# Edge sort carries two packed fp16 values per edge instead of four: target offset, source tag, buffer layout and the wide-span path

A Trainium2 kernel in raw Bass, reviewed for correctness before it was run.

## The reference

~~~python
import numpy as np
import jax
import jax.numpy as jnp
def _softmax(x, axis=-1):
    return jax.nn.softmax(x, axis=axis)
def _gelu(x):
    return jax.nn.gelu(x, approximate=True)
def _silu(x):
    return jax.nn.silu(x)
def _sigmoid(x):
    return jax.nn.sigmoid(x)
def _layernorm(x, axis=-1, eps=1e-05):
    m = jnp.mean(x, axis=axis, keepdims=True)
    v = jnp.var(x, axis=axis, keepdims=True)
    return (x - m) / jnp.sqrt(v + eps)
def _scatter_add(tgt, idx, src, axis=0):
    return tgt.at[idx].add(src)
def _segment_sum(src, seg, n):
    return jax.ops.segment_sum(src, seg, n)
kernel_name = 'mk_gnn_resnorm_d1_gnn_r8_f53b0b'
def setup_inputs(seed: int=0):
    np.random.seed(seed)
    _w = jnp.asarray
    def _rec_inputs():
        import jax
        import jax.numpy as jnp
        _gk = jax.random.key(seed)
        x = -0.0001006 + 1 * jax.random.normal(jax.random.fold_in(_gk, 1), (6250, 96), jnp.float32)
        src = jax.random.randint(jax.random.fold_in(_gk, 2), (200000,), 0, 6250, jnp.int32)
        dst = jnp.minimum((6250 * jax.random.uniform(jax.random.fold_in(_gk, 3), (200000,)) ** 2.0).astype(jnp.int32), 49999)
        _o = jnp.argsort(dst, stable=True)
        src = src[_o]
        dst = dst[_o]
        return (x, src, dst)
    x, src, dst = _rec_inputs()
    def _L0_gnn_setup():
        import jax, jax.numpy as jnp
        import numpy as np
        N_NODES = 6250
        N_EDGES = 100000
        D_MODEL = 96
        HEADS = 4
        key = jax.random.key(seed)
        ks = jax.random.split(key, 6)
        scale = 1.0 / np.sqrt(D_MODEL)
        return {'embeds': jax.random.normal(ks[0], (N_NODES, D_MODEL), dtype=jnp.float32), 'qW': jax.random.normal(ks[1], (D_MODEL, D_MODEL), dtype=jnp.float32) * scale, 'kW': jax.random.normal(ks[2], (D_MODEL, D_MODEL), dtype=jnp.float32) * scale, 'vW': jax.random.normal(ks[3], (D_MODEL, D_MODEL), dtype=jnp.float32) * scale, 'rows': jax.random.randint(ks[4], (N_EDGES,), 0, N_NODES, dtype=jnp.int32), 'cols': jax.random.randint(ks[5], (N_EDGES,), 0, N_NODES, dtype=jnp.int32)}
    _L0_gnn_all = _L0_gnn_setup()
    _L0_gnn_in = {k: v for k, v in _L0_gnn_all.items() if k in ('qW', 'kW', 'vW')}
    del _L0_gnn_all
    return {'x': x, 'src': src, 'dst': dst, 'L0_gnn_qW': _L0_gnn_in['qW'], 'L0_gnn_kW': _L0_gnn_in['kW'], 'L0_gnn_vW': _L0_gnn_in['vW']}
def reference(x, src, dst, L0_gnn_qW, L0_gnn_kW, L0_gnn_vW):
    import jax
    import jax.numpy as jnp
    def _L0_gnn_ref(embeds, qW, kW, vW, rows, cols):
        import jax, jax.numpy as jnp
        import numpy as np
        N_NODES = 6250
        N_EDGES = 100000
        D_MODEL = 96
        HEADS = 4
        nvar, d = embeds.shape
        dh = d // HEADS
        e = rows.shape[0]
        q = (embeds[rows] @ qW).reshape(e, HEADS, dh)
        k = (embeds[cols] @ kW).reshape(e, HEADS, dh)
        v = (embeds[cols] @ vW).reshape(e, HEADS, dh)
        scores = jnp.clip(jnp.einsum('ehd,ehd->eh', q, k), -10.0, 10.0)
        exp_s = jnp.exp(scores)
        norms = jax.ops.segment_sum(exp_s, rows, num_segments=nvar)[rows]
        w = exp_s / (norms + 1e-08)
        res = jax.ops.segment_sum(w[:, :, None] * v, rows, num_segments=nvar).reshape(nvar, d)
        return embeds + res
    x = _layernorm(x + _L0_gnn_ref(x, L0_gnn_qW, L0_gnn_kW, L0_gnn_vW, src, dst), axis=-1)
    return x
_drawn_inputs = setup_inputs
def setup_inputs(seed=0):
    import zlib
    import numpy as np
    out = dict(_drawn_inputs(seed))
    spreads = {}
    factors = {}
    for name, (base, spread) in spreads.items():
        noise = np.random.default_rng([zlib.crc32(name.encode()), seed]).standard_normal(out[name].shape)
        drawn = base * np.exp(spread * noise) if base else spread * noise
        out[name] = jnp.asarray(drawn.astype(out[name].dtype))
    for name, factor in factors.items():
        out[name] = (out[name] * factor).astype(out[name].dtype)
    return out
~~~

## The kernel before

This version passed the check below.

Parts that the change does not touch are left out, as marked.

~~~python
from contextlib import ExitStack
import concourse.bass as bass
from concourse import mybir
ALU = mybir.AluOpType
ACT = mybir.ActivationFunctionType
AX = mybir.AxisListType
F32 = mybir.dt.float32
BF16 = mybir.dt.bfloat16
F16 = mybir.dt.float16
I32 = mybir.dt.int32
U32 = mybir.dt.uint32
P = 128
HEADS = 4
CLIP = 10.0
EPS_W = 1e-8
EPS_LN = 1e-5
COLS = 14
QUAD = 2
RUN = 4
RB = 4
NCH = RB * RUN
HC = 2
KPART = 4
TSLOT = 4
WROW = 196
TAG = 192
BLK = 4
PAIR = 2
CH = BLK * PAIR
SBI = 8
HOTS = 4
HOTF = 8
MSGS = 4
LQ = 3
LA = 7
GSEM = 2
PSEM = 4
HI, LO = 7, 8
HG = 16
PB = 1
UP = 64
RUN_BITS, P_BITS = 2, 7
FAR = 1 << 20
def gnn_program(nc, x, src, dst, wq, wk, wv, out):
    N, D = x.shape
    E = src.shape[0]
    DH = D // HEADS
    NT = -(-N // P)
    NB = NT + 1
    FULL_NT = N // P
    NREST = N - FULL_NT * P
    NTAB = (NT + 1) * P
    EIT = COLS * P
    ITERS = -(-E // EIT)
    EDGE_ROWS = 96
    EREST = E - (ITERS - 1) * EIT
    NG = ITERS
    NQ = NG // QUAD
    HB = COLS // HC
    GH = QUAD * HB
    KPARTS = NCH // KPART
    RUNS = RB * P
    MOST_RUNS = (E + (RUN - 1) * NT * NG) // RUN
    NPAIR = -(-(MOST_RUNS // P + NT) // PAIR)
    NBLK = NPAIR * PAIR
    FULL = MOST_RUNS // P
    NBATCH = NG // HG
    PIECES = NBATCH // PB
    HROWS = HI * HG
    TT = UP + NB
    JS = -(-NPAIR // SBI)
    PER_J = SBI * PAIR
    HALF_J = PER_J // 2
    ALIGN = 4
    FRONT = LA * PAIR
    assert all((FRONT + HALF_J - lag * PAIR) % ALIGN == 0 for lag in (LQ, LA)) and HALF_J % ALIGN == 0
    SORTED = NBLK * P
    AW = D + HEADS
    NV = 4
    TW = (NV - 1) * NCH
    TI = FULL_NT // TSLOT
    assert TI % 2 == 0
    HALF = TSLOT // 2
    XRING = 3
    CLEAR_STEPS = 10
    CLEARS = 4
    assert ITERS <= P and NG % (2 * QUAD) == 0 and NT == FULL_NT + 1 and FULL_NT % TSLOT == 0
    assert COLS * P + (RUN - 1) * NB <= RUNS * RUN <= 2048 and SORTED < FAR and NBLK < 2048
    assert RUN == 1 << RUN_BITS and P == 1 << P_BITS and NCH == KPARTS * KPART and EDGE_ROWS < ITERS - 1
    assert NG == HG * NBATCH and NBATCH % PB == 0 and NB <= HI * LO and HROWS <= P and TT <= P and NT <= CLEARS * (TI + 1)
    assert FULL + NT <= NBLK and FULL <= 512 and PIECES == 7 and TI == 12 and COLS * P <= 2048
    CUTS = (0, 15, 29, 41, NT)
    CHUNKS = list(zip(CUTS, CUTS[1:]))
    DIVIDED = (2, 3)
    kv3 = nc.dram_tensor("kv3_table", (NTAB, 3 * 2 * D), BF16).ap()
    rows_dram = nc.dram_tensor("sorted_rows", (SORTED, RUN * WROW), F32).ap()
    local_dram = nc.dram_tensor("sorted_local", (2, QUAD * NCH, P), F16).ap()
    with ExitStack() as ctx:
        def sb(name, shape, dt):
            return ctx.enter_context(nc.sbuf_tensor(name, shape, dt))
        def sem(name):
            return ctx.enter_context(nc.semaphore(name))
        def sems(name, n):
            return [sem(f"{name}{i}") for i in range(n)]
        ident_f = sb("ident_f", [P, P], F32)
        before_f = sb("before_f", [P, P], F32)
        ones_f = sb("ones_f", [P, P], F32)
        ident_b = sb("ident_b", [P, P], BF16)
        ident_h = sb("ident_h", [P, P], F16)
        below_h = sb("below_h", [P, P], F16)
        below2_h = sb("below2_h", [P, 2, UP], F16)
        ones_h = sb("ones_h", [P, 8], F16)
        one_row = sb("one_row", [P, NG], F32)
        node_col = sb("node_col", [P, 1], F32)
        far_col = sb("far_col", [P, 1], F32)
        node_row = sb("node_row", [P, P, HC], F16)
        node1_row = sb("node1_row", [P, P, CH], BF16)
        tile_row = sb("tile_row", [P, NB, HC], F16)
        ch_row = sb("ch_row", [P, NCH, HC], F16)
        run_row = sb("run_row", [P, RUNS], F16)
        blk_row = sb("blk_row", [P, NBLK], F16)
        pad_rows = sb("pad_rows", [P, RUN * WROW], F32)
        q3 = sb("q3", [P, NB, 3, D], BF16)
        acc = sb("acc", [P, NB, AW], F32)
        cols_work = sb("cols_work", [P, 6, NG * COLS // 2], F32)
        def columns(n):
            return cols_work[:, n, :].bitcast(F16).rearrange("p (g c) -> p g c", c=COLS)
        src_tile, src_tag, dst_hi, dst_lo, dst_local, inner = (columns(n) for n in range(6))
        x_all = cols_work[:].rearrange("p a b -> p (a b)")[:, 0:NT * D].rearrange("p (t d) -> p t d", t=NT)
        run0 = sb("run0", [P, NG], F32)
        slot0 = sb("slot0", [P, NG], F16)
        step3 = sb("step3", [P, NG, 3], BF16)
        base_i = sb("base_i", [1, NG], I32)
        tile_i = sb("tile_i", [1, FRONT + (JS + 1) * PER_J + 2], I32)
        start_i = sb("start_i", [1, JS * PER_J], I32)
        flag_i = sb("flag_i", [1, 1], I32)
        WORK = 28360
        work = sb("work", [P, WORK], F32)
        top = [0]
        def share(at, shape, dt):
            n = 1
            for d in shape:
                n *= d
            words = -(-n // 2) if dt in (BF16, F16) else n
            assert at + words <= WORK, (at, words)
            top[0] = max(top[0], at + words)
            v = work[:, at:at + words]
            v = v if dt == F32 else v.bitcast(dt)
# ... lines 149 to 152 left out
            return v.rearrange(f"p ({names}) -> p {names}",
                               **{f"d{i}": d for i, d in enumerate(shape)}), at + words
        payload, at = share(0, [2, QUAD, NCH, WROW], F32)
        far_rows, at = share(at, [NCH // 2, 2, 3, D], BF16)
        brow, at = share(at, [2, QUAD, NCH * P], F16)
        MOVE_END = at
        edge_i, at = share(0, [EIT], I32)
# ... lines 160 to 162 left out
        col_i, at = share(at, [NG, COLS], I32)
        dcol_i, EDGES_END = share(at, [NG, COLS], I32)
        at = max(EDGES_END, MOVE_END)
        in_row, n = share(at, [RB, P], BF16)
        of_row, _ = share(n, [RB, P], BF16)
        high_hot, n = share(at, [2, PB, HI, HG * COLS], F16)
        low_hot, n = share(n, [2, PB, LO, HG * COLS], F16)
        found, n = share(n, [NBATCH, LO, HG], F16)
        spread_h, m = share(n - NBATCH * LO * HG // 2, [LO, 2, UP], F16)
        found_end = max(n, m)
        hits, at = share(at, [1, QUAD, HB, NB, HC], F16)
        masked, at = share(at, [GH, NB, HC], F16)
        oneh, at = share(at, [GH, P, HC], F16)
        onej, at = share(at, [GH, NCH, HC], F16)
        vals, at = share(at, [GH, NV, NCH, HC], F16)
        ONEHOTS_END = at
        x_in, _ = share(at, [XRING, TSLOT, D], F32)
        picked, at = share(at, [2, NCH * P], F16)
        stair, at = share(at, [2, RUNS], BF16)
        xT, xT_end = share(at, [2, TSLOT, P], F32)
        window, at = share(at, [QUAD, 2, 3, D], BF16)
        sorted_v, at = share(at, [8, QUAD, TW], F32)
        at = max(at, xT_end)
        local_v, at = share(at, [P], F16)
        local_rows, at = share(at, [P], F16)
        place_now, at = share(at, [2, QUAD, RB], F32)
        dst_now, at = share(at, [NCH], F32)
        dst_part, at = share(at, [NCH], F32)
        place_now, dst_now = place_now.bitcast(U32), dst_now.bitcast(U32)
        slot_f, at = share(at, [GH * HC], F32)
        x_i, at = share(at, [GH * HC], I32)
        part_i, at = share(at, [GH * HC], I32)
        low_i, at = share(at, [GH * HC], I32)
        high_i, at = share(at, [GH * HC], I32)
        part_h, at = share(at, [GH, HC], F16)
        ch_h, at = share(at, [GH, HC], F16)
        assert found_end <= ONEHOTS_END
        high_row, at = share(at, [HI, HG * COLS], F16)
        place_i, at = share(at, [3], I32)
        in_col, at = share(at, [1], F32)
        of_col, at = share(at, [1], F32)
# ... lines 204 to 253 left out
        def ps(name, words):
            return ctx.enter_context(nc.psum_tensor(name, [P, words], F32))
# ... lines 256 to 362 left out
        NCONST = 44
        RANK_STEPS = 9
# ... lines 365 to 429 left out
        TARGETS_AT = {2: (0, 1), 3: (2, 3)}
        BASES_AT = 3
        PIECES_AT = {4: (0, 1), 5: (2, 3), 6: (4, 5), 7: (6,)}
        def turn_cols(n):
            return min(4, COLS - 4 * n)
        def columns_of(held, n):
            return held[:, :, 4 * n:4 * n + turn_cols(n)].rearrange("p i k -> p k i")
        def turned_edges(n):
            return turn_in[n % 2][:, 0:turn_cols(n) * ITERS].rearrange("p (k i) -> p k i", k=turn_cols(n))
        STAT_INV = 1
        STAT_MEAN, STAT_VAR = (2, 3, 5, 7), (4, 6, 8, 9)
        n = [hi - lo for lo, hi in CHUNKS]
        SQUARES = (n[0], n[0] + n[1], n[0] + n[1] + 1 + n[2], NT + 2)
        ROOTS = (n[0] + n[1] + 1, n[0] + n[1] + n[2] + 2, NT + 3, NT + 4)
# ... lines 444 to 449 left out
        def _(pool):
# ... lines 451 to 496 left out
            pool.memset(stair, 0.0).then_inc(consts, 1)
            pool.memset(local_v, 0.0).then_inc(consts, 1)
            pool.memset(inner, 0.0).then_inc(consts, 1)
            pool.memset(tile_i[:, 0:FRONT], 0).then_inc(later_consts, 1)
            pool.iota(tile_i[:, FRONT + FULL:FRONT + FULL + NT], [[1, NT]], base=0, channel_multiplier=0
# ... lines 502 to 519 left out
            pool.wait_ge(tails_out, 16 * NT)
            pool.memset(payload[:, :, :, :, TAG + 1:WROW].rearrange("p o u c w -> p (o u c) w"), 0.0).then_inc(pads_made, 1)
            pool.wait_ge(pads_made, 2)
            last_place = pool.to_reg(SORTED - 1)
            last_row = pool.to_reg(NTAB - 1)
            def filled(u, at_c):
                for part in range(KPARTS):
                    group_done(pool, pay_made[part], u, at_c)
                group_done(pool, tag_kept, u, at_c)
            def scatter(u, at_c, p):
                group_done(pool, place_made, u, at_c)
                pool.sem_inc(pool_turn, 1)
                for b in range(RB):
                    pool.indirect_dma_start(
                        out=rows_dram, out_offset=bass.IndirectOffsetOnAxis(ap=place_now[:, p, u, b:b + 1], axis=0),
                        in_=payload[:, p, u, b * RUN:(b + 1) * RUN, :].rearrange("p k w -> p (k w)"), in_offset=None,
                        bounds_check=last_place, oob_is_err=False).then_inc(scattered[p][u], 16)
            def fast(c, p):
                at_c = counts(pool, c, G2, 1)
                for u in range(QUAD):
                    filled(u, at_c)
                    scatter(u, at_c, p)
            SLOW = 6
            FAR_COLS = NCH // 2
            def slow(c, p):
                at_c, at = counts(pool, c, G2, 1), pool.snap(c & 7)
                for u in range(QUAD):
                    made = [pool.snap(c * (QUAD * SLOW) + (u * SLOW + n)) for n in range(1, SLOW + 1)]
                    gathered = [pool.snap(c * (QUAD * NCH * 16) + (u * 2 + n) * (FAR_COLS * 16)) for n in (1, 2)]
                    filled(u, at_c)
                    here = sorted_v[:, bass.ds(at, 1), u, :].rearrange("p o w -> p (o w)")
                    pool.sem_inc(pool_turn, 1)
                    pool.tensor_tensor(dst_part, here[:, NCH:2 * NCH], here[:, 2 * NCH:3 * NCH], ALU.add
                                       ).then_inc(slow_step, 1)
                    pool.wait_ge(slow_step, made[0])
                    pool.sem_inc(pool_turn, 1)
                    pool.tensor_copy(dst_now, dst_part).then_inc(slow_step, 1)
                    pool.wait_ge(slow_step, made[1])
                    pool.sem_inc(pool_turn, 1)
                    for part in range(2):
                        for k in range(FAR_COLS):
                            col = part * FAR_COLS + k
                            pool.indirect_dma_start(
                                out=far_rows[:, k].rearrange("p x a b -> p (x a b)"), out_offset=None,
                                in_=kv3, in_offset=bass.IndirectOffsetOnAxis(ap=dst_now[:, col:col + 1], axis=0),
                                bounds_check=last_row, oob_is_err=False).then_inc(fetched, 16)
                        to = payload[:, p, u, part * FAR_COLS:(part + 1) * FAR_COLS, 0:2 * D].rearrange("p c (x d) -> p c x d", x=2)
                        pool.wait_ge(fetched, gathered[part])
                        pool.tensor_tensor(to, far_rows[:, :, :, 0], far_rows[:, :, :, 1], ALU.add
                                           ).then_inc(slow_step, 1)
                        pool.wait_ge(slow_step, made[2 * part + 2])
                        pool.tensor_tensor(to, to, far_rows[:, :, :, 2], ALU.add).then_inc(slow_step, 1)
                        pool.wait_ge(slow_step, made[2 * part + 3])
                        pool.sem_inc(pool_turn, 1)
                    scatter(u, at_c, p)
            with pool.If(over == 0):
                with pool.Fori(0, NQ // 2) as i:
                    for p in range(2):
                        fast(pool.snap(i * 2 + p), p)
            with pool.Else():
                with pool.Fori(0, NQ // 2) as i:
                    for p in range(2):
                        slow(pool.snap(i * 2 + p), p)
            def weigh(j, drain=False):
                at_j = counts(pool, j, P2, 1 - P2)
                for s in range(SBI):
                    if at := lagged(s, 4, j, drain):
# ... lines 587 to 589 left out
                        pool.tensor_tensor(
                            now[:, :, 0:D].rearrange("p c (h f) -> p c h f", h=HEADS),
                            blk[:, k, :, :, D:2 * D].rearrange("p m c (h f) -> p (m c) h f", h=HEADS),
                            now[:, :, D:AW].unsqueeze(3).to_broadcast([P, CH, HEADS, DH]),
                            ALU.mult).then_inc(msg_made[k % PSEM], 1)
            second_phase(pool, weigh)
            pool.wait_ge(stat_made, STAT_INV)
# ... lines 597 to 599 left out
        def _(sp):
# ... lines 601 to 608 left out
            rows_of_x(0)
            for flat, held in ((src, edge_i), (dst, dest_i)):
                sp.dma_start(held[0:EDGE_ROWS, :], flat[0:EDGE_ROWS * EIT].rearrange("(i e) -> i e", e=EIT)
                             ).then_inc(edges_in, 16)
            for n, w in enumerate((wk, wv, wq)):
                sp.dma_start(weights[0:D, n * D:(n + 1) * D], w).then_inc(loads, 16)
            sp.wait_ge(dve_step, 2)
# ... lines 616 to 714 left out
        def _(act):
            def turned_x(t):
# ... lines 717 to 719 left out
                if t >= 2:
                    act.wait_ge(proj_made, 2 * (t - 1))
                act.activation(xT[0:D, t % 2, 0:n, 0:rows], xT_ps[t % 2][:, 0:n, 0:rows], ACT.Copy).then_inc(xT_kept, 1)
            def high(t):
                if t >= 2:
# ... lines 725 to 730 left out
            def mid(t):
                act.wait_ge(rest_made, 2 * t + 2)
                act.activation(parts3[:, t % 2, :, :, 1], rest[:, t % 2], ACT.Copy).then_inc(mid_made, 1)
            def keep_q(t):
                act.wait_ge(low_made, t + 1)
                act.activation(q3[:, t * TSLOT:(t + 1) * TSLOT], parts3[:, t % 2, :, 2], ACT.Copy).then_inc(q_kept, 1)
            turned_x(0)
            turned_x(1)
            for t in range(TI + 1):
# ... lines 740 to 745 left out
                for n in TARGETS_AT.get(t, ()):
                    act.wait_ge(turned_dst, n + 1)
                    act.activation(columns_of(dcol_i, n), turned_edges(n), ACT.Copy).then_inc(kept_dst, 1)
                if t + 2 <= TI:
                    turned_x(t + 2)
            act.wait_ge(proj_made, 2 * TI + 1)
            act.activation(last3[0:NREST, :, 0], proj_ps[0][0:NREST, 0], ACT.Copy).then_inc(high_made, 1)
            keep_q(TI - 1)
            act.wait_ge(rest_made, 2 * TI + 1)
            act.activation(last3[0:NREST, :, 1], rest[0:NREST, TI % 2, 0], ACT.Copy).then_inc(mid_made, 1)
            act.wait_ge(low_made, TI + 1)
            act.wait_ge(consts, NCONST)
            act.activation(q3[0:NREST, FULL_NT], last3[0:NREST, 2], ACT.Copy).then_inc(q_kept, 1)
            def emit(a, b, c, p=None):
                if c is not None:
                    p = parity(c, p)
                    done_c = counts(act, c, G2, 1)
                    at_c = bass.ds(low_bits(act, c, 7), 1)
                def rows(u):
                    moved_out(act, u, c, p)
                    act.activation(payload[:, p, u, :, TAG], sorted_v[:, at_c, u, 0:NCH].rearrange("p o w -> p (o w)"),
                                   ACT.Copy).then_inc(tag_kept[u % GSEM], 1)
                    for part in range(KPARTS):
                        group_done(act, kv_made[part], u, done_c)
                        act.activation(payload[:, p, u, KPART * part:KPART * (part + 1), 0:2 * D].rearrange("p (b k) w -> p b k w", b=2),
                                       kv_ps[part % 2], ACT.Copy).then_inc(pay_made[part][u % GSEM], 1)
                if b is not None:
                    b1 = plus(act, b, 1)
                    act.wait_ge(sort_made, b1)
                    if not zero(b):
                        act.wait_ge(local_turned, b)
                    act.activation(local_v[:, 0:QUAD * NCH].rearrange("p (u j) -> p u j", u=QUAD), sort_ps[:, :, TW:TW + NCH], ACT.Copy)
                    act.activation(sorted_v[:, bass.ds(low_bits(act, b, 7), 1)].rearrange("p o u w -> p (o u) w"),
                                   sort_ps[:, :, 0:TW], ACT.Copy).then_inc(values_kept, 1)
                if b is not None:
                    if not zero(b):
                        act.wait_ge(local_out, times(act, b, 16))
                    act.wait_ge(local_turned, b1)
                    act.activation(local_rows[0:QUAD * NCH, :], turned_v[0:QUAD * NCH], ACT.Copy).then_inc(local_rows_made, 1)
                if c is not None:
                    rows(0)
                    rows(1)
            first_phase(act, emit)
            all_moved(act)
            def attend(j, drain=False):
                at_j = counts(act, j, P2, -P2)
                loaded = counts(act, j, 16 * PAIR, 16 * PAIR)
                for s in range(SBI):
                    if at := lagged(s, 0, j, drain):
                        k, back = at
                        act.wait_ge(blk_in[k], loaded[16 * PAIR])
                        act.activation(tags[:, k, :].rearrange("p (m c) -> p m c", m=PAIR), blk[:, k, :, :, TAG],
                                       ACT.Copy).then_inc(tag_made[k % PSEM], 1)
                    if at := lagged(s, 4, j, drain):
                        k, back = at
# ... lines 801 to 804 left out
                    if at := lagged(s, 2, j, drain):
                        k, back = at
                        pair_done(act, turned_made, k, back, at_j)
                        ring_free(act, q_made, k, back, at_j, 2)
                        act.activation(hot_T[:, k % 2], turned[k % 2], ACT.Copy).then_inc(hotT_made[k % PSEM], 1)
                        pair_done(act, hot_made, k, back, at_j)
                        ring_free(act, sum_made, k, back, at_j, HOTF)
                        act.activation(hot_f[:, k % HOTF], hot[:, k % HOTS].rearrange("p n c -> p c n"), ACT.Copy
                                       ).then_inc(hotf_made[k % PSEM], 1)
            second_phase(act, attend)
# ... lines 815 to 833 left out
        def _(pe):
            IDENT_F = 11
# ... lines 836 to 844 left out
            def project(t):
                pe.wait_ge(xT_kept, t + 1)
                for h in range(2):
# ... lines 848 to 852 left out
                    mm.then_inc(proj_made, 1)
            def turn_edges(n, held, done):
                for k in range(turn_cols(n)):
                    at = 4 * n + k
# ... lines 857 to 937 left out
            def emit(a, b, c, p=None):
# ... lines 939 to 944 left out
                def kv(u):
# ... lines 946 to 957 left out
                    for k in range(NCH):
# ... lines 959 to 970 left out
                        if k % KPART == KPART - 1:
                            mm.then_inc(kv_made[part][u % GSEM], 1)
                def turn_places():
                    pe.wait_ge(values_kept, b1)
                    pe.transpose(turned_v, local_v, ident_h[:]).then_inc(local_turned, 1)
                def sort(u):
                    pe.wait_ge(oneh_made[u], b1)
                    if u == 0:
                        pe.wait_ge(vals_made, times(pe, b, NV, NV))
                        if not zero(b):
                            pe.wait_ge(local_rows_made, b)
# ... lines 982 to 1047 left out
        def _(dve):
# ... lines 1049 to 1074 left out
            of_run = [stair[last, n].rearrange("p (b i) -> p b i", b=RB) for n in range(2)]
            link(dve.tensor_scalar(of_run[1], in_row[last], in_col[last], None, ALU.mult))
            link(dve.scalar_tensor_tensor(of_run[0], of_row[last], of_col[last], of_run[1], ALU.mult, ALU.add))
            link(dve.tensor_copy(of_run[1], of_run[0]))
            link(dve.tensor_scalar(place_i[:, 1:2], place_i[:, 0:1], float(-(-2048 // HG)), None, ALU.mult))
            link(dve.tensor_single_scalar(place_i[:, 2:3], place_i[:, 1:2], 11, ALU.logical_shift_right))
            link(dve.tensor_scalar(high_col, place_i[:, 2:3], float(LO), None, ALU.mult))
            link(dve.tensor_scalar(next_col, high_col, float(-LO), None, ALU.add))
            link(dve.scalar_tensor_tensor(group_col, place_i[:, 2:3], float(-HG), place_i[:, 0:1], ALU.mult, ALU.add))
            link(dve.tensor_single_scalar(place_i[:, 1:2], place_i[:, 0:1], UP - 1, ALU.bitwise_and))
            link(dve.tensor_scalar(tail_col, place_i[:, 1:2], float(P), float(P * FULL), ALU.mult, ALU.add))
            link(dve.tensor_scalar(select_h, spread_h, next_col, None, ALU.is_equal))
            link(dve.scalar_tensor_tensor(select_h, spread_h, high_col, select_h, ALU.is_equal, ALU.subtract))
# ... lines 1088 to 1090 left out
            dve.wait_ge(kept_src, 4)
            bits = edge_i.rearrange("p (g c) -> p g c", c=COLS)[:, 0:NG]
            link(dve.tensor_scalar(bits, col_i, 7, LO - 1, ALU.logical_shift_right, ALU.bitwise_and))
            link(dve.tensor_copy(src_lo, bits))
            link(dve.tensor_single_scalar(bits, col_i, 7, ALU.logical_shift_right))
            link(dve.tensor_copy(src_tile, bits))
            rest_of(2)
            dve.wait_ge(edges_f, 2)
            link(dve.tensor_reduce(span[0:ITERS, 0:1], dest_f[0:ITERS], AX.X, ALU.min))
            dve.tensor_scalar(diag[0:ITERS], ident_f[0:ITERS, 0:ITERS], span[0:ITERS, 0:1], None, ALU.mult
                              ).then_inc(diag_made, 1)
            link(dve.tensor_reduce(span[0:ITERS, 1:2], dest_f[0:ITERS], AX.X, ALU.max))
            dve.tensor_tensor(over_f[0:ITERS, :], span[0:ITERS, 1:2], span[0:ITERS, 0:1], ALU.subtract
                              ).then_inc(diag_made, 1)
            rest_of(3)
            dve.wait_ge(base_made, 1)
            dve.wait_ge(kept_dst, 4)
            link(dve.tensor_tensor(dst_local, dcol_i, base_ps.unsqueeze(2).to_broadcast([P, NG, COLS]),
                                   ALU.subtract))
            link(dve.tensor_copy(base_i[:], base_ps[0:1, :]))
            link(dve.tensor_reduce(flag_f[0:1], over_ps, AX.X, ALU.max))
            link(dve.tensor_scalar(flag_i[:], flag_f[0:1], float(P - 1), None, ALU.is_gt))
            def target_parts():
                link(dve.tensor_single_scalar(bits, dcol_i, (1 << 20) - P, ALU.bitwise_and))
                link(dve.tensor_copy(dst_hi, bits))
                link(dve.tensor_single_scalar(bits, dcol_i, P - 1, ALU.bitwise_and))
                link(dve.tensor_copy(dst_lo, bits))
            def source_tags():
                link(dve.tensor_single_scalar(bits, col_i, P - 1, ALU.bitwise_and))
                link(dve.tensor_scalar(src_tag, bits, 1.0, None, ALU.add))
            def order(ns):
                for n in ns:
                    now = same[:, 0:NG * (COLS - n)].rearrange("p (g c) -> p g c", g=NG)
                    link(dve.tensor_tensor(now, src_tile[:, :, n:COLS], src_tile[:, :, 0:COLS - n], ALU.is_equal))
                    link(dve.tensor_tensor(inner[:, :, n:COLS], inner[:, :, n:COLS], now, ALU.add))
            def piece(i):
                if i >= 2:
                    dve.wait_ge(piece_made, i - 1)
                of = slice(i * PB * HG, (i + 1) * PB * HG)
                for held, values, row, n, op in ((high_hot, src_tile, high_row, HI, ALU.is_ge),
                                                 (low_hot, src_lo, low_row, LO, ALU.is_equal)):
                    dve.tensor_tensor(held[:, i % 2],
                                      values[:, of, :].rearrange("p (b g) c -> p b (g c)", b=PB).unsqueeze(2)
                                      .to_broadcast([P, PB, n, HG * COLS]),
                                      row.unsqueeze(1).to_broadcast([P, PB, n, HG * COLS]), op).then_inc(piece_hot, 1)
            def find(i):
                dve.wait_ge(piece_made, i + 1)
                dve.scalar_tensor_tensor(
                    found[0:HROWS, i * PB:(i + 1) * PB].rearrange("p b l g -> p b (l g)"),
                    group_h[0:HROWS].rearrange("p l g -> p (l g)").unsqueeze(1).to_broadcast([HROWS, PB, LO * HG]),
                    group_col[0:HROWS], found_ps[i % 2], ALU.is_equal, ALU.mult).then_inc(found_made, 1)
            earlier = ()
            for t in sorted(PIECES_AT):
# ... lines 1144 to 1155 left out
            t_, u_, tt = slice(0, NB), slice(UP, TT), slice(0, TT)
            link(dve.tensor_scalar(cnt_i[tt], hist_ps, float(RUN - 1), None, ALU.add))
            link(dve.tensor_single_scalar(cnt_i[tt], cnt_i[tt], RUN_BITS, ALU.logical_shift_right))
            link(dve.tensor_copy(runs_f[tt], cnt_i[tt]))
            link(dve.tensor_tensor_scan(upto[tt], one_row[tt], runs_f[tt], 0.0, ALU.mult, ALU.add))
            link(dve.tensor_copy(total_i[tt, 0:1], upto[tt, NG - 1:NG]))
            link(dve.tensor_single_scalar(total_i[tt, 1:2], total_i[tt, 0:1], 7, ALU.logical_shift_right))
# ... lines 1163 to 1203 left out
            def hit(q):
                return dve.tensor_tensor(
                    hits[:, 0].rearrange("p u h t c -> p (u h) t c"),
                    src_tile[:, bass.ds(times(dve, q, QUAD), QUAD), :].rearrange("p u (h c) -> p (u h) c", h=HB)
                    .unsqueeze(2).to_broadcast([P, GH, NB, HC]),
                    tile_row[:].unsqueeze(1).to_broadcast([P, GH, NB, HC]), ALU.is_equal)
            def emit(a, b, c, p=None):
                if a is not None:
                    a1 = plus(dve, a, 1)
                if c is not None:
                    p = parity(c, p)
                    done_c = counts(dve, c, G2, 1 - G2)
                    half = bass.ds(low_bits(dve, c, 1), 1)
                def ranked(n):
                    dve.wait_ge(rank_step, times(dve, a, RANK_STEPS, n))
# ... lines 1219 to 1223 left out
                def pick(u):
# ... lines 1225 to 1230 left out
                    dve.tensor_scalar(stair[0:TT, u % 2], run_row[0:TT, :],
                                      run0[0:TT, bass.ds(times(dve, c, QUAD, u), 1)], None, ALU.is_ge
                                      ).then_inc(stair_made[u % GSEM], 1)
                def place(u):
                    group_done(dve, dest_made, u, done_c)
                    moved_out(dve, u, c, p)
                    with nc.allow_low_precision(reason="whole numbers below 2**24"):
                        dve.tensor_reduce(place_now[:, p, u], dest_ps[:, u], AX.X, ALU.add).then_inc(place_made[u % GSEM], 1)
                def quad_of(t, q):
                    return t[:, bass.ds(times(dve, q, QUAD), QUAD), :].rearrange("p u (h c) -> p (u h) c", h=HB)
                def values():
                    ranked(RANK_STEPS - 1)
                    if not zero(a):
                        dve.wait_ge(sort_made, a)
                    dve.tensor_tensor(onej, ch_h.unsqueeze(2).to_broadcast([P, GH, NCH, HC]),
                                      ch_row[:].unsqueeze(1).to_broadcast([P, GH, NCH, HC]), ALU.is_equal
                                      ).then_inc(rank_step, 1)
                    ranked(RANK_STEPS)
                    for v, held in enumerate((src_tag, dst_hi, dst_lo, dst_local)):
                        dve.tensor_tensor(vals[:, :, v], onej, quad_of(held, a).unsqueeze(2)
                                          .to_broadcast([P, GH, NCH, HC]), ALU.mult).then_inc(vals_made, 1)
                def parts(i):
                    at = slice(i * GH // 2, (i + 1) * GH // 2)
                    dve.tensor_tensor(oneh[:, at], part_h[:, at].unsqueeze(2).to_broadcast([P, GH // 2, P, HC]),
                                      node_row[:].unsqueeze(1).to_broadcast([P, GH // 2, P, HC]), ALU.is_equal
                                      ).then_inc(oneh_made[i], 1)
                def mask(u):
                    if u == 0:
                        dve.wait_ge(slots_made, a1)
                    dve.tensor_tensor(masked[:, HB * u:HB * (u + 1)], hits[:, 0, u],
                                      slots[:, u, :].unsqueeze(1).unsqueeze(3).to_broadcast([P, HB, NB, HC]),
                                      ALU.mult).then_inc(masked_made, 1)
                def slot_sums():
                    dve.wait_ge(masked_made, times(dve, a, QUAD, QUAD))
                    dve.tensor_reduce(slot_f.rearrange("p (g c) -> p g c", g=GH), masked.rearrange("p g t c -> p g c t"),
                                      AX.X, ALU.add).then_inc(rank_step, 1)
                def ranks():
                    ranked(1)
                    dve.tensor_tensor(slot_f.rearrange("p (g c) -> p g c", g=GH),
                                      slot_f.rearrange("p (g c) -> p g c", g=GH), quad_of(inner, a), ALU.add
                                      ).then_inc(rank_step, 1)
                    ranked(2)
                    dve.tensor_copy(x_i, slot_f).then_inc(rank_step, 1)
                    ranked(3)
                    dve.tensor_scalar(part_i, x_i, RUN_BITS, P - 1, ALU.logical_shift_right, ALU.bitwise_and
                                      ).then_inc(rank_step, 1)
                    dve.tensor_scalar(high_i, x_i, P_BITS, RUNS * RUN // P - RUN, ALU.logical_shift_right, ALU.bitwise_and
                                      ).then_inc(rank_step, 1)
                    dve.tensor_single_scalar(low_i, x_i, RUN - 1, ALU.bitwise_and).then_inc(rank_step, 1)
                    ranked(4)
                    dve.tensor_copy(part_h.rearrange("p g c -> p (g c)"), part_i).then_inc(rank_step, 1)
# ... lines 1282 to 1309 left out
            def attend(j, drain=False):
# ... lines 1311 to 1323 left out
                for s in range(SBI):
                    add(s, 0)
                    if at := lagged(s, 4, j, drain):
                        k, back = at
                        pair_done(dve, score_made, k, back, at_j)
                        dve.tensor_scalar(clipped[:, k].rearrange("p c h -> p (c h)"), score[:, k], -CLIP, CLIP,
                                          ALU.max, ALU.min).then_inc(clip_made[k % PSEM], 1)
                    add(s, 1)
                    if at := lagged(s, 1, j, drain):
# ... lines 1333 to 1338 left out
                    if at := lagged(s, 3, j, drain):
# ... lines 1340 to 1342 left out
                        dve.tensor_tensor(qk.rearrange("p (m c) d -> p m c d", m=PAIR), q_ps[k % 2],
                                          blk[:, k, :, :, 0:D], ALU.mult).then_inc(qk_made[k % PSEM], 1)
                    if s == 1:
                        tiles_of(dve, tiles, j, LA, 1)
# ... lines 1347 to 1359 left out
            def means(c):
# ... lines 1361 to 1367 left out
                link(dve.tensor_reduce(stat[:, 0, lo:hi], y, AX.X, ALU.add))
                dve.tensor_scalar(stat[:, 1, lo:hi], stat[:, 0, lo:hi], -1.0 / D, None, ALU.mult).then_inc(stat_made, 1)
            def variances(c):
                lo, hi = CHUNKS[c]
# ... lines 1372 to 1393 left out
_INS = ["x", "src", "dst", "L0_gnn_qW", "L0_gnn_kW", "L0_gnn_vW"]
def kernel(**inputs):
# ... lines 1396 to 1400 left out
    for name in _INS:
        a = np.ascontiguousarray(inputs[name])
        arrays[f"in_{name}"] = a
        args.append(nc.dram_tensor(f"in_{name}", a.shape, mybir.dt.from_np(a.dtype), kind="ExternalInput").ap())
    x, src, dst, wq, wk, wv = args
    out = nc.dram_tensor("out", arrays["in_x"].shape, F32, kind="ExternalOutput").ap()
# ... lines 1407 to 1410 left out
~~~

## The change

Each edge now takes two fp16 values through the one-hot sort: the low ten bits of its target's offset from the group's base, and a tag that packs the source's place in its tile with the remaining high bits of that offset. This halves the vals multiplies on VectorE and the columns that the sort matmul streams, and it shrinks `vals`, `sorted_v` and the live fp16 columns. The normal path uses tag and offset as they are, because a group there spans fewer than 128 targets. The wide-span path on GpSimd unpacks the high bits with a round-to-nearest constant, rebuilds the absolute target from `base_f`, and writes the clean tag back into the payload.

~~~diff
--- before.py
+++ after.py
@@ -75,10 +75,12 @@
     FRONT = LA * PAIR
     assert all((FRONT + HALF_J - lag * PAIR) % ALIGN == 0 for lag in (LQ, LA)) and HALF_J % ALIGN == 0
     SORTED = NBLK * P
     AW = D + HEADS
-    NV = 4
-    TW = (NV - 1) * NCH
+    NV = 2
+    TW = NV * NCH
+    SPREAD_BITS, TAG_BITS = 10, 8
+    ROUND = 1.5 * 2.0 ** 23
     TI = FULL_NT // TSLOT
     assert TI % 2 == 0
     HALF = TSLOT // 2
     XRING = 3
@@ -124,14 +126,15 @@
         acc = sb("acc", [P, NB, AW], F32)
         cols_work = sb("cols_work", [P, 6, NG * COLS // 2], F32)
         def columns(n):
             return cols_work[:, n, :].bitcast(F16).rearrange("p (g c) -> p g c", c=COLS)
-        src_tile, src_tag, dst_hi, dst_lo, dst_local, inner = (columns(n) for n in range(6))
+        src_tile, src_tag, dst_near, inner = (columns(n) for n in range(4))
         x_all = cols_work[:].rearrange("p a b -> p (a b)")[:, 0:NT * D].rearrange("p (t d) -> p t d", t=NT)
         run0 = sb("run0", [P, NG], F32)
         slot0 = sb("slot0", [P, NG], F16)
         step3 = sb("step3", [P, NG, 3], BF16)
         base_i = sb("base_i", [1, NG], I32)
+        base_f = sb("base_f", [P, NG], F32)
         tile_i = sb("tile_i", [1, FRONT + (JS + 1) * PER_J + 2], I32)
         start_i = sb("start_i", [1, JS * PER_J], I32)
         flag_i = sb("flag_i", [1, 1], I32)
         WORK = 28360
@@ -174,8 +177,9 @@
         masked, at = share(at, [GH, NB, HC], F16)
         oneh, at = share(at, [GH, P, HC], F16)
         onej, at = share(at, [GH, NCH, HC], F16)
         vals, at = share(at, [GH, NV, NCH, HC], F16)
+        at = max(at, found_end)
         ONEHOTS_END = at
         x_in, _ = share(at, [XRING, TSLOT, D], F32)
         picked, at = share(at, [2, NCH * P], F16)
         stair, at = share(at, [2, RUNS], BF16)
@@ -187,8 +191,9 @@
         local_rows, at = share(at, [P], F16)
         place_now, at = share(at, [2, QUAD, RB], F32)
         dst_now, at = share(at, [NCH], F32)
         dst_part, at = share(at, [NCH], F32)
+        far_part, at = share(at, [NCH], F32)
         place_now, dst_now = place_now.bitcast(U32), dst_now.bitcast(U32)
         slot_f, at = share(at, [GH * HC], F32)
         x_i, at = share(at, [GH * HC], I32)
         part_i, at = share(at, [GH * HC], I32)
@@ -538,9 +543,9 @@
                 at_c = counts(pool, c, G2, 1)
                 for u in range(QUAD):
                     filled(u, at_c)
                     scatter(u, at_c, p)
-            SLOW = 6
+            SLOW = 13
             FAR_COLS = NCH // 2
             def slow(c, p):
                 at_c, at = counts(pool, c, G2, 1), pool.snap(c & 7)
                 for u in range(QUAD):
@@ -548,14 +553,31 @@
                     gathered = [pool.snap(c * (QUAD * NCH * 16) + (u * 2 + n) * (FAR_COLS * 16)) for n in (1, 2)]
                     filled(u, at_c)
                     here = sorted_v[:, bass.ds(at, 1), u, :].rearrange("p o w -> p (o w)")
                     pool.sem_inc(pool_turn, 1)
-                    pool.tensor_tensor(dst_part, here[:, NCH:2 * NCH], here[:, 2 * NCH:3 * NCH], ALU.add
+                    pool.tensor_scalar(far_part, here[:, 0:NCH], 1.0 - P, 2.0 ** -TAG_BITS, ALU.add, ALU.mult
                                        ).then_inc(slow_step, 1)
                     pool.wait_ge(slow_step, made[0])
                     pool.sem_inc(pool_turn, 1)
+                    pool.tensor_scalar(far_part, far_part, ROUND, None, ALU.add).then_inc(slow_step, 1)
+                    pool.wait_ge(slow_step, made[1])
+                    pool.sem_inc(pool_turn, 1)
+                    pool.tensor_scalar(far_part, far_part, -ROUND, None, ALU.add).then_inc(slow_step, 1)
+                    pool.wait_ge(slow_step, made[2])
+                    pool.sem_inc(pool_turn, 1)
+                    pool.tensor_scalar(dst_part, far_part, float(1 << SPREAD_BITS), None, ALU.mult).then_inc(slow_step, 1)
+                    pool.wait_ge(slow_step, made[3])
+                    pool.tensor_tensor(dst_part, dst_part, here[:, NCH:TW], ALU.add).then_inc(slow_step, 1)
+                    pool.wait_ge(slow_step, made[4])
+                    pool.tensor_tensor(dst_part, dst_part, base_f[:, bass.ds(pool.snap(c * QUAD + u), 1)].to_broadcast([P, NCH]),
+                                       ALU.add).then_inc(slow_step, 1)
+                    pool.wait_ge(slow_step, made[5])
+                    pool.sem_inc(pool_turn, 1)
                     pool.tensor_copy(dst_now, dst_part).then_inc(slow_step, 1)
-                    pool.wait_ge(slow_step, made[1])
+                    pool.tensor_scalar(far_part, far_part, -float(1 << TAG_BITS), None, ALU.mult).then_inc(slow_step, 1)
+                    pool.wait_ge(slow_step, made[7])
+                    pool.tensor_tensor(payload[:, p, u, :, TAG], far_part, here[:, 0:NCH], ALU.add).then_inc(slow_step, 1)
+                    pool.wait_ge(slow_step, made[8])
                     pool.sem_inc(pool_turn, 1)
                     for part in range(2):
                         for k in range(FAR_COLS):
                             col = part * FAR_COLS + k
@@ -566,11 +588,11 @@
                         to = payload[:, p, u, part * FAR_COLS:(part + 1) * FAR_COLS, 0:2 * D].rearrange("p c (x d) -> p c x d", x=2)
                         pool.wait_ge(fetched, gathered[part])
                         pool.tensor_tensor(to, far_rows[:, :, :, 0], far_rows[:, :, :, 1], ALU.add
                                            ).then_inc(slow_step, 1)
-                        pool.wait_ge(slow_step, made[2 * part + 2])
+                        pool.wait_ge(slow_step, made[2 * part + 9])
                         pool.tensor_tensor(to, to, far_rows[:, :, :, 2], ALU.add).then_inc(slow_step, 1)
-                        pool.wait_ge(slow_step, made[2 * part + 3])
+                        pool.wait_ge(slow_step, made[2 * part + 10])
                         pool.sem_inc(pool_turn, 1)
                     scatter(u, at_c, p)
             with pool.If(over == 0):
                 with pool.Fori(0, NQ // 2) as i:
@@ -773,9 +795,9 @@
                     b1 = plus(act, b, 1)
                     act.wait_ge(sort_made, b1)
                     if not zero(b):
                         act.wait_ge(local_turned, b)
-                    act.activation(local_v[:, 0:QUAD * NCH].rearrange("p (u j) -> p u j", u=QUAD), sort_ps[:, :, TW:TW + NCH], ACT.Copy)
+                    act.activation(local_v[:, 0:QUAD * NCH].rearrange("p (u j) -> p u j", u=QUAD), sort_ps[:, :, NCH:TW], ACT.Copy)
                     act.activation(sorted_v[:, bass.ds(low_bits(act, b, 7), 1)].rearrange("p o u w -> p (o u) w"),
                                    sort_ps[:, :, 0:TW], ACT.Copy).then_inc(values_kept, 1)
                 if b is not None:
                     if not zero(b):
@@ -1104,21 +1126,22 @@
                               ).then_inc(diag_made, 1)
             rest_of(3)
             dve.wait_ge(base_made, 1)
             dve.wait_ge(kept_dst, 4)
-            link(dve.tensor_tensor(dst_local, dcol_i, base_ps.unsqueeze(2).to_broadcast([P, NG, COLS]),
+            link(dve.tensor_tensor(dcol_i, dcol_i, base_ps.unsqueeze(2).to_broadcast([P, NG, COLS]),
                                    ALU.subtract))
             link(dve.tensor_copy(base_i[:], base_ps[0:1, :]))
+            link(dve.tensor_copy(base_f[:], base_ps))
             link(dve.tensor_reduce(flag_f[0:1], over_ps, AX.X, ALU.max))
             link(dve.tensor_scalar(flag_i[:], flag_f[0:1], float(P - 1), None, ALU.is_gt))
             def target_parts():
-                link(dve.tensor_single_scalar(bits, dcol_i, (1 << 20) - P, ALU.bitwise_and))
-                link(dve.tensor_copy(dst_hi, bits))
-                link(dve.tensor_single_scalar(bits, dcol_i, P - 1, ALU.bitwise_and))
-                link(dve.tensor_copy(dst_lo, bits))
+                link(dve.tensor_single_scalar(bits, dcol_i, (1 << SPREAD_BITS) - 1, ALU.bitwise_and))
+                link(dve.tensor_copy(dst_near, bits))
+                link(dve.tensor_scalar(dcol_i, dcol_i, SPREAD_BITS, TAG_BITS, ALU.logical_shift_right,
+                                       ALU.logical_shift_left))
             def source_tags():
                 link(dve.tensor_single_scalar(bits, col_i, P - 1, ALU.bitwise_and))
-                link(dve.tensor_scalar(src_tag, bits, 1.0, None, ALU.add))
+                link(dve.scalar_tensor_tensor(src_tag, bits, 1.0, dcol_i, ALU.add, ALU.add))
             def order(ns):
                 for n in ns:
                     now = same[:, 0:NG * (COLS - n)].rearrange("p (g c) -> p g c", g=NG)
                     link(dve.tensor_tensor(now, src_tile[:, :, n:COLS], src_tile[:, :, 0:COLS - n], ALU.is_equal))
@@ -1245,9 +1268,9 @@
                     dve.tensor_tensor(onej, ch_h.unsqueeze(2).to_broadcast([P, GH, NCH, HC]),
                                       ch_row[:].unsqueeze(1).to_broadcast([P, GH, NCH, HC]), ALU.is_equal
                                       ).then_inc(rank_step, 1)
                     ranked(RANK_STEPS)
-                    for v, held in enumerate((src_tag, dst_hi, dst_lo, dst_local)):
+                    for v, held in enumerate((src_tag, dst_near)):
                         dve.tensor_tensor(vals[:, :, v], onej, quad_of(held, a).unsqueeze(2)
                                           .to_broadcast([P, GH, NCH, HC]), ALU.mult).then_inc(vals_made, 1)
                 def parts(i):
                     at = slice(i * GH // 2, (i + 1) * GH // 2)
~~~

## The check

The check is the build for the chip, then a run in the instruction-level simulator with its race detector on. The run must end, and the outputs must be finite and agree with the reference within bounds. The ways it can end:

A. it passes
B. a data race: two accesses to the same memory (SBUF, PSUM or DRAM) that nothing orders, a PSUM bank conflict among them
C. a semaphore race: a wait that different increments can meet, or an increment or clear that is not ordered with a wait and can change what the wait sees
D. deadlock or hang: instructions wait on each other for ever, whether the build finds the cycle, the simulator stops, or the run times out
E. NaN or inf turns up in an output or on the way
F. wrong values: finite, but they differ from the reference by more than the check allows
G. a read of memory that was never written or still holds another tile's data, or an access out of bounds
H. the build refuses the kernel: no space, an operand or instruction that the hardware rules do not allow, or a check of the builder such as low-precision accumulation
I. the chip stops the program with an error

## The review, before the run

**Packing.** The base is each group's minimum, so the offset in `dcol_i` is non-negative. It is at most 6249, so the far part is at most 6 and the tag at most 6·256+128 = 1664, exact in fp16. `dst_near` is at most 1023. A group of 1792 edges spans about 112 targets at most, with a deviation near 3. The flag therefore stays 0, `fast` runs, and the tag equals the old one.

**Order of the parts.** `source_tags` now needs `dcol_i` already shifted by `target_parts`. The calls are in a left-out part; the order of definition suggests the right order. `link` chains the reuse of `bits`. Links change by +1 near `base_f` and −1 in `target_parts`, so later `dve_step` values are unchanged.

**Counts.** `vals_made` rises by 2 per trip and PE waits for `times(pe, b, NV, NV)`, which is consistent. In `slow` there are 13 increments. The waits use `made[0..5]`, `made[7]`, `made[8]`, then `2*part+9` and `2*part+10`, ending at `made[12]`: correct. Rounding (t−127)/256 for t in 0..128 stays above −0.5, so the far part is right, empty slots included.

**Work layout.** `vals` now ends at 22808 and `found_end` is 22816 if `MOVE_END` (18944) is the larger start. The new `max` keeps `x_in` clear of `spread_h`. `xT` ends at 26400 and `sorted_v` at 26464, so `local_v` is clear of both. `sorted_v` still overlaps `xT`, but ACT writes it only after `sort_made`, behind PE's projections. The 448 bytes of `base_f` fit among the visible tensors.

**PSUM.** ACT reads `sort_ps[:, :, NCH:TW]` and `0:TW`, which are the two value planes; `TW` equals `NV*NCH`. No new bank sharing is visible.

**Registers.** `slow` snaps 13 step values instead of 6. This is more pressure at build, probably affordable.

**`cols_work` deserves the least trust.** It keeps six columns of 784 words, because `x_all` overlays all 4704 words (49·96). Before, all six columns were written on every partition. `inner` was column 5, words 3920..4703, cleared by `pool.memset(inner, 0.0)`. Now `(columns(n) for n in range(4))` puts `inner` in column 3, and nothing visible writes columns 4 and 5 before the load of x.

The last node tile has 6250 − 48·128 = 106 rows. A load of x fills `x_all[0:106, 48]`. Partitions 106..127 of words 4608..4703 receive nothing from it. Earlier those bytes held `inner`: small fp16 counts that read as finite fp32. Now they were never written, so the simulator holds NaN there.

The tail arithmetic runs over all 128 partitions: `dve.tensor_reduce(stat[:, 0, lo:hi], y, AX.X, ALU.add)`, with a last chunk of 41..49. `y` must contain x, since the residual is 2x + res, so these lanes very likely read the unwritten words and produce NaN. VectorE's lanes are independent along the free dimension (the Trainium skill, "VectorE: DVE Perf Modes"), so NaN stays in partitions 106..127, which are not output rows. It is still NaN on the way. Only a clear of that tail in the left-out load code would save it. The old layout needed none, and an early clear would have collided with `inner`.

The repair is to leave `inner` in column 5, or to clear the last tile of `x_all` after the columns are dead and before the tail load.

Chances: A 0.28, B 0.04, C 0.02, D 0.02, E 0.36, F 0.05, G 0.17, H 0.05, I 0.01.

Forecast: E

## The result

The version read memory that it had not written, or went out of bounds.

~~~text
RuntimeError: Attempt to read data for sbuf tensor cols_work (id: 26) accessed memory that's partially uninitialized
~~~

## The repair

A later version passed the same check. Against the failing version:

~~~diff
--- before.py
+++ after.py
@@ -121,19 +121,19 @@
         ch_row = sb("ch_row", [P, NCH, HC], F16)
         run_row = sb("run_row", [P, RUNS], F16)
         blk_row = sb("blk_row", [P, NBLK], F16)
         pad_rows = sb("pad_rows", [P, RUN * WROW], F32)
         q3 = sb("q3", [P, NB, 3, D], BF16)
         acc = sb("acc", [P, NB, AW], F32)
         cols_work = sb("cols_work", [P, 6, NG * COLS // 2], F32)
         def columns(n):
             return cols_work[:, n, :].bitcast(F16).rearrange("p (g c) -> p g c", c=COLS)
-        src_tile, src_tag, dst_near, inner = (columns(n) for n in range(4))
+        src_tile, src_tag, dst_near, inner = (columns(n) for n in (0, 1, 2, 5))
         x_all = cols_work[:].rearrange("p a b -> p (a b)")[:, 0:NT * D].rearrange("p (t d) -> p t d", t=NT)
         run0 = sb("run0", [P, NG], F32)
         slot0 = sb("slot0", [P, NG], F16)
         step3 = sb("step3", [P, NG, 3], BF16)
         base_i = sb("base_i", [1, NG], I32)
         base_f = sb("base_f", [P, NG], F32)
         tile_i = sb("tile_i", [1, FRONT + (JS + 1) * PER_J + 2], I32)
         start_i = sb("start_i", [1, JS * PER_J], I32)
         flag_i = sb("flag_i", [1, 1], I32)
@@ -187,18 +187,20 @@
         window, at = share(at, [QUAD, 2, 3, D], BF16)
         sorted_v, at = share(at, [8, QUAD, TW], F32)
         at = max(at, xT_end)
         local_v, at = share(at, [P], F16)
         local_rows, at = share(at, [P], F16)
         place_now, at = share(at, [2, QUAD, RB], F32)
         dst_now, at = share(at, [NCH], F32)
         dst_part, at = share(at, [NCH], F32)
         far_part, at = share(at, [NCH], F32)
+        tag_part, at = share(at, [NCH], F32)
+        base_part, at = share(at, [NCH], F32)
         place_now, dst_now = place_now.bitcast(U32), dst_now.bitcast(U32)
         slot_f, at = share(at, [GH * HC], F32)
         x_i, at = share(at, [GH * HC], I32)
         part_i, at = share(at, [GH * HC], I32)
         low_i, at = share(at, [GH * HC], I32)
         high_i, at = share(at, [GH * HC], I32)
         part_h, at = share(at, [GH, HC], F16)
         ch_h, at = share(at, [GH, HC], F16)
         assert found_end <= ONEHOTS_END
@@ -538,66 +540,70 @@
                     pool.indirect_dma_start(
                         out=rows_dram, out_offset=bass.IndirectOffsetOnAxis(ap=place_now[:, p, u, b:b + 1], axis=0),
                         in_=payload[:, p, u, b * RUN:(b + 1) * RUN, :].rearrange("p k w -> p (k w)"), in_offset=None,
                         bounds_check=last_place, oob_is_err=False).then_inc(scattered[p][u], 16)
             def fast(c, p):
                 at_c = counts(pool, c, G2, 1)
                 for u in range(QUAD):
                     filled(u, at_c)
                     scatter(u, at_c, p)
-            SLOW = 13
+            SLOW = 15
             FAR_COLS = NCH // 2
             def slow(c, p):
                 at_c, at = counts(pool, c, G2, 1), pool.snap(c & 7)
                 for u in range(QUAD):
                     made = [pool.snap(c * (QUAD * SLOW) + (u * SLOW + n)) for n in range(1, SLOW + 1)]
                     gathered = [pool.snap(c * (QUAD * NCH * 16) + (u * 2 + n) * (FAR_COLS * 16)) for n in (1, 2)]
                     filled(u, at_c)
                     here = sorted_v[:, bass.ds(at, 1), u, :].rearrange("p o w -> p (o w)")
                     pool.sem_inc(pool_turn, 1)
-                    pool.tensor_scalar(far_part, here[:, 0:NCH], 1.0 - P, 2.0 ** -TAG_BITS, ALU.add, ALU.mult
-                                       ).then_inc(slow_step, 1)
+                    pool.tensor_tensor(tag_part, here[:, 0:NCH], one_row[:, 0:NCH], ALU.mult).then_inc(slow_step, 1)
+                    pool.tensor_tensor(dst_part, here[:, NCH:TW], one_row[:, 0:NCH], ALU.mult).then_inc(slow_step, 1)
+                    pool.tensor_tensor(base_part, base_f[:, bass.ds(pool.snap(c * QUAD + u), 1)].to_broadcast([P, NCH]),
+                                       one_row[:, 0:NCH], ALU.mult).then_inc(slow_step, 1)
                     pool.wait_ge(slow_step, made[0])
                     pool.sem_inc(pool_turn, 1)
+                    pool.tensor_scalar(far_part, tag_part, 1.0 - P, 2.0 ** -TAG_BITS, ALU.add, ALU.mult
+                                       ).then_inc(slow_step, 1)
+                    pool.wait_ge(slow_step, made[3])
+                    pool.sem_inc(pool_turn, 1)
                     pool.tensor_scalar(far_part, far_part, ROUND, None, ALU.add).then_inc(slow_step, 1)
-                    pool.wait_ge(slow_step, made[1])
+                    pool.wait_ge(slow_step, made[4])
                     pool.sem_inc(pool_turn, 1)
-                    pool.tensor_scalar(far_part, far_part, -ROUND, None, ALU.add).then_inc(slow_step, 1)
-                    pool.wait_ge(slow_step, made[2])
-                    pool.sem_inc(pool_turn, 1)
-                    pool.tensor_scalar(dst_part, far_part, float(1 << SPREAD_BITS), None, ALU.mult).then_inc(slow_step, 1)
-                    pool.wait_ge(slow_step, made[3])
-                    pool.tensor_tensor(dst_part, dst_part, here[:, NCH:TW], ALU.add).then_inc(slow_step, 1)
-                    pool.wait_ge(slow_step, made[4])
-                    pool.tensor_tensor(dst_part, dst_part, base_f[:, bass.ds(pool.snap(c * QUAD + u), 1)].to_broadcast([P, NCH]),
-                                       ALU.add).then_inc(slow_step, 1)
+                    pool.tensor_scalar(far_part, far_part, -ROUND, float(1 << SPREAD_BITS), ALU.add, ALU.mult
+                                       ).then_inc(slow_step, 1)
                     pool.wait_ge(slow_step, made[5])
+                    pool.tensor_tensor(dst_part, dst_part, far_part, ALU.add).then_inc(slow_step, 1)
+                    pool.wait_ge(slow_step, made[6])
+                    pool.tensor_tensor(dst_part, dst_part, base_part, ALU.add).then_inc(slow_step, 1)
+                    pool.wait_ge(slow_step, made[7])
                     pool.sem_inc(pool_turn, 1)
                     pool.tensor_copy(dst_now, dst_part).then_inc(slow_step, 1)
-                    pool.tensor_scalar(far_part, far_part, -float(1 << TAG_BITS), None, ALU.mult).then_inc(slow_step, 1)
-                    pool.wait_ge(slow_step, made[7])
-                    pool.tensor_tensor(payload[:, p, u, :, TAG], far_part, here[:, 0:NCH], ALU.add).then_inc(slow_step, 1)
-                    pool.wait_ge(slow_step, made[8])
+                    pool.tensor_scalar(far_part, far_part, -(2.0 ** (TAG_BITS - SPREAD_BITS)), None, ALU.mult
+                                       ).then_inc(slow_step, 1)
+                    pool.wait_ge(slow_step, made[9])
+                    pool.tensor_tensor(payload[:, p, u, :, TAG], far_part, tag_part, ALU.add).then_inc(slow_step, 1)
+                    pool.wait_ge(slow_step, made[10])
                     pool.sem_inc(pool_turn, 1)
                     for part in range(2):
                         for k in range(FAR_COLS):
                             col = part * FAR_COLS + k
                             pool.indirect_dma_start(
                                 out=far_rows[:, k].rearrange("p x a b -> p (x a b)"), out_offset=None,
                                 in_=kv3, in_offset=bass.IndirectOffsetOnAxis(ap=dst_now[:, col:col + 1], axis=0),
                                 bounds_check=last_row, oob_is_err=False).then_inc(fetched, 16)
                         to = payload[:, p, u, part * FAR_COLS:(part + 1) * FAR_COLS, 0:2 * D].rearrange("p c (x d) -> p c x d", x=2)
                         pool.wait_ge(fetched, gathered[part])
                         pool.tensor_tensor(to, far_rows[:, :, :, 0], far_rows[:, :, :, 1], ALU.add
                                            ).then_inc(slow_step, 1)
-                        pool.wait_ge(slow_step, made[2 * part + 9])
+                        pool.wait_ge(slow_step, made[2 * part + 11])
                         pool.tensor_tensor(to, to, far_rows[:, :, :, 2], ALU.add).then_inc(slow_step, 1)
-                        pool.wait_ge(slow_step, made[2 * part + 10])
+                        pool.wait_ge(slow_step, made[2 * part + 12])
                         pool.sem_inc(pool_turn, 1)
                     scatter(u, at_c, p)
             with pool.If(over == 0):
                 with pool.Fori(0, NQ // 2) as i:
                     for p in range(2):
                         fast(pool.snap(i * 2 + p), p)
             with pool.Else():
                 with pool.Fori(0, NQ // 2) as i:
                     for p in range(2):
~~~

## Which parts matter

Each of these was run through the same check:

- only the part of the repair at lines 130 to 130 (from `src_tile, src_tag, dst_near, inner = (columns(n) for n in range(4))`) of the failing version: passed the check
- only the part of the repair at lines 196 to 196 (from `place_now, dst_now = place_now.bitcast(U32), dst_now.bitcast(U32)`) of the failing version: read memory that it had not written, or went out of bounds, as before
- only the part of the repair at lines 547 to 547 (from `SLOW = 13`) of the failing version: read memory that it had not written, or went out of bounds, as before
- only the part of the repair at lines 592 to 594 (from `pool.wait_ge(slow_step, made[2 * part + 9])`) of the failing version: was refused by the build ("IndexError: list index out of range /   line 1430, in kernel: gnn_program(nc, x, src, dst, wq, wk, wv, out) /   line 454, in gnn_program: @block.gpsimd")

## Why

The fault is the line `src_tile, src_tag, dst_near, inner = (columns(n) for n in range(4))`. It moves `inner` from column 5 of `cols_work` to column 3.

`cols_work` holds six columns of `NG * COLS // 2` = 112·14/2 = 784 words. `x_all` overlays all of them: `NT * D` = 49·96 = 4704 = 6·784. Column 5 is words 3920..4703. The last node tile, `x_all[:, 48]`, is words 4608..4703, which lie wholly inside column 5.

In the old version `inner` was column 5. `pool.memset(inner, 0.0)` wrote it on all 128 partitions, so the last tile's words were always defined. When x was loaded later, tiles 0..47 filled every partition. Tile 48 has only 6250 − 48·128 = 106 rows, so partitions 106..127 of those 96 words kept the old `inner` data. That data is small fp16 counts, which read as finite fp32.

After the change `inner` is words 2352..3135, and no column name covers column 5. In tile 48 no printed line then writes the 22 partitions below the last row. A later instruction, by inference, reads tile 48 over all 128 partitions, and 106 of them hold data. This matches the tool's wording, "accessed memory that's partially uninitialized", for `cols_work`.

The message names the tensor and not the instruction. `dve.tensor_reduce(stat[:, 0, lo:hi], y, AX.X, ALU.add)` runs over all partitions, but what makes `y`, and the load into `x_all`, are in left-out lines. Which instruction read first is therefore not settled.

The repair's line is `(columns(n) for n in (0, 1, 2, 5))`. Run alone it passed, so it is sufficient. It also narrows the place. Columns 3 and 4 stay without a name in the passing version, so the missing bytes were in column 5. Tile 48 is the only tile there that a load of x leaves short.

The line restores a defined value and cures the read as the check sees it. It gives those lanes no meaning: they hold leftover `inner` bits, which belong to no output row because `NREST` is 106. Clearing the last tile before its load would be the direct form (not run).

The rest of the repair is not needed to cure this failure:

- The new scratch `tag_part` and `base_part` alone failed as before.
- `SLOW = 15` alone failed as before.
- The new wait indices alone were refused by the build. At part 1, `2 * part + 11` is 13, while `made` has 13 entries, 0..12.

The rewritten arithmetic in the middle of `slow` was not run on its own. With `SLOW = 15` alone, the first trip's second group would wait for 16 where 13 + 1 = 14 increments exist. A run through `slow` should therefore have hung, unless the refused read came first. It ended as before instead, which suggests these inputs take `fast`, and then no run above tests `slow`. Why that path was rewritten is not settled.

## On a chip

Probably only the checker objects. On a chip those lanes would hold whatever SBUF had before, and the Trainium skill ("VectorE: DVE Perf Modes") says each partition lane is independent along the free dimension, so rows 0..105 would not see it. That no left-out line mixes partitions of the last tile, or sends rows 106..127 anywhere, is not shown.

## The review in hindsight

The review found the fault, its words and partitions, and the repair that passed, "leave `inner` in column 5", but it chose E and gave G only 0.17.

The step that went wrong is "It is still NaN on the way." That the unwritten words hold NaN in the simulator was right, but the review treated the fill as a value that would flow into the sums and be caught as NaN. It did not ask whether the read itself would be refused first. By its own account the instruction reads bytes that nothing wrote, which is case G by definition. In event order that read comes before any NaN can be produced from it.

"Only a clear of that tail in the left-out load code would save it" was a fair reservation, since that code is not printed.

The deciding work was right. It compared the size of `x_all` with six columns, saw that two columns had lost their writer, and set the last tile's 106 rows against reads over 128 partitions.

## What to carry to other kernels

When a change shrinks or moves a view into a shared buffer, list every other view of the same bytes and ask which of them relied on the old writer. A memset made for one view can be the only thing that defines the ragged tail of another. For the last, short tile, compare the partitions that the load fills with the partitions that later instructions read. If they read more, the read of unwritten bytes can itself be the first failure, before any NaN is seen.
